# A change to a kernel

A Trainium2 kernel in raw Bass. Each change is traced through the code before it is run; then its result is given, and at the end why.

## The inputs

From the reference program:

~~~python
kernel_name = 'mk_flamingo_gated_d2_seqx_r4_a7a548'
~~~

The reference program's inputs, by name, type and shape:

~~~text
x: float32 [16, 256, 256]
ctx_1024: float32 [16, 256, 256]
g_xattn: float32 [2]
g_ffn: float32 [2]
L0_xattn_igate_w: float32 [8, 768]
L0_xattn_igate_b: float32 [8]
L0_xattn_fgate_w: float32 [8, 768]
L0_xattn_fgate_b: float32 [8]
L0_xattn_ln_scale: float32 [256]
L0_ffn_W_fc: float32 [1024, 256]
L0_ffn_b_fc: float32 [1024]
L0_ffn_A_fc: float32 [16, 256]
L0_ffn_B_fc: float32 [1024, 16]
L0_ffn_W_proj: float32 [256, 1024]
L0_ffn_b_proj: float32 [256]
L0_ffn_A_proj: float32 [16, 1024]
L0_ffn_B_proj: float32 [256, 16]
L1_xattn_Wq: float32 [256, 256]
L1_xattn_Wkv: float32 [256, 512]
L1_xattn_Wc: float32 [256, 256]
L1_ffn_router_w: float32 [256, 8]
L1_ffn_router_b: float32 [8]
L1_ffn_w1: float32 [8, 256, 512]
L1_ffn_b1: float32 [8, 512]
L1_ffn_w2: float32 [8, 512, 256]
L1_ffn_b2: float32 [8, 256]
L1_ffn_sw1: float32 [2, 256, 512]
L1_ffn_sb1: float32 [2, 512]
L1_ffn_sw2: float32 [2, 512, 256]
L1_ffn_sb2: float32 [2, 256]
~~~

## The kernel

This version passes the check below. Parts that the changes do not touch are left out, as marked.

~~~python
from contextlib import ExitStack
import numpy as np
import concourse.bass as bass
from concourse import mybir
from concourse.alu_op_type import AluOpType as ALU
F32 = mybir.dt.float32
F32R = mybir.dt.float32r
BF16 = mybir.dt.bfloat16
ACT = mybir.ActivationFunctionType
AX = mybir.AxisListType
RMAX = bass.bass_isa.ReduceOp.max
P = 128
# ... lines 13 to 21 left out
def after(engine, semaphore, value):
    if not isinstance(value, int) or value > 0:
        engine.wait_ge(semaphore, value)
# ... lines 25 to 36 left out
class Chain:
    def __init__(self, engine, semaphore, per, passed=None):
        self.engine, self.semaphore, self.per, self.passed = engine, semaphore, per, passed
    def begin(self, n):
        self.base, self.step = n * self.per, 0
    def __call__(self, instruction):
        self.step += 1
        assert self.step <= self.per
        instruction.then_inc(self.semaphore, 1)
        if self.passed is None:
            self.engine.wait_ge(self.semaphore, self.base + self.step)
        else:
            alone(self.engine, self.semaphore, self.base + self.step, self.passed)
def pipeline(engine, count, order, parts, head=3):
    offsets = [offset for _, offset in order]
    loops = (count - max(offsets) - head) // 2
    def step(n, u):
        for name, offset in order:
            if name in parts and not (isinstance(n, int) and not 0 <= n + offset < count):
                parts[name](n + offset, (u + offset) % 2)
# ... lines 57 to 63 left out
class Mlstm:
    B, S, D, H = 16, 256, 256, 8
# ... lines 66 to 68 left out
    ROWS = LO + H
class FirstInputs:
    def __init__(self, nc, ctx, sem, ctx_in, ctx_t, ln_scale, ln_s, m_dram):
        S, D, H, J = Mlstm.S, Mlstm.D, Mlstm.H, Mlstm.J
# ... lines 73 to 85 left out
class LoraWeights:
    LATE = 2
    BANKS = 4
    def __init__(self, nc, ctx, w_fc_t, rank):
        self.ctx = ctx
        def sb(name, shape, dt=F32R):
            return ctx.enter_context(nc.sbuf_tensor("b_" + name, shape, dt))
        self.R, self.D, self.FF = rank, 256, w_fc_t.shape[2]
        self.KD, self.KF = self.D // P, self.FF // P
# ... lines 95 to 103 left out
    def hold_zt(self, nc, ctx):
        self.zt_hi, self.zt_lo = [ctx.enter_context(nc.sbuf_tensor(f"b_zt_{part}", [P, self.KD, 4 * P], F32R, side="right"))
# ... lines 106 to 108 left out
        self.banks = self.ctx.enter_context(nc.psum_tensor("b_banks", [P, self.BANKS, 512], F32))
# ... lines 110 to 123 left out
        self.x, self.gates = t["x"], t["gates"]
        self.w_fc_t, self.b_fc, self.w_pr_t, self.b_pr = t["w_fc_t"], t["b_fc"], t["w_pr_t"], t["b_pr"]
        self.lora_down, self.lora_up = t["lora_down"], t["lora_up"]
class GateRows:
    HALVES = 2
    LAST = 2
    def __init__(self, nc, ctx, sem, tok_all, ident, m_dram):
        B, S, H, J = Mlstm.B, Mlstm.S, Mlstm.H, Mlstm.J
        def sb(name, shape):
            return ctx.enter_context(nc.sbuf_tensor("ar_" + name, shape, F32))
        self.N = B * H // self.HALVES
        self.gates = sb("gates", [P, 2, S])
# ... lines 136 to 145 left out
        self.tok_all, self.ident, self.m_dram = tok_all, ident, m_dram
    def part(self, tile, k):
        return tile[self.N * k:self.N * (k + 1), :]
    def place(self, queue, n, source, placed):
        H, S, LO = Mlstm.H, Mlstm.S, Mlstm.LO
        for at, dst in ((0, self.f), (LO, self.gate_i)):
            for b in range(2):
                row = H * (2 * n + b)
# ... lines 154 to 167 left out
        act.activation(small, self.part(self.size, k), ACT.Exp, scale=-1.0).then_inc(self.exp_done, 1)
        act.wait_ge(self.exp_done, k + 1)
        act.activation(small, small, ACT.Ln, bias=1.0).then_inc(self.ln_done, 1)
    def scans(self, dve, k):
        step = Chain(dve, self.scan, 2)
# ... lines 173 to 177 left out
        step(dve.scalar_tensor_tensor(out=log_f, in0=f, scalar=0.0, in1=small, op0=ALU.min, op1=ALU.subtract))
# ... lines 179 to 189 left out
        rows, done = ((self.a, self.a_done), (self.thr, self.thr_done))[i]
# ... lines 191 to 206 left out
    B, S, H, J = Mlstm.B, Mlstm.S, Mlstm.H, Mlstm.J
# ... lines 208 to 211 left out
        sem = cleared_semaphores(nc, ctx, "a_")
        first = FirstInputs(nc, ctx, sem, ctx_in, ctx_t, ln_scale, lora.ln_s, m_dram)
        rows = GateRows(nc, ctx, sem, tok_all, ident, m_dram)
# ... lines 215 to 217 left out
def mlstm_gates(nc, src, x_all, tanh_g, ident, half_neg, ctx_t, gate_w, gate_b, qt_all, rows, lora, first):
    B, S, D, H, J, LO, ROWS = Mlstm.B, Mlstm.S, Mlstm.D, Mlstm.H, Mlstm.J, Mlstm.LO, Mlstm.ROWS
    T = 2 * J
    TOK = T * P
    STEPS = B // 2
    KR = 4
    R, G = lora.R, lora.G
    with ExitStack() as ctx:
        def sb(name, shape, dt=F32):
            return ctx.enter_context(nc.sbuf_tensor("ag_" + name, shape, dt))
        def bank(name, shape):
            return ctx.enter_context(nc.psum_tensor("ag_" + name, shape, F32))
        sem = cleared_semaphores(nc, ctx, "ag_")
# ... lines 231 to 257 left out
        z_done, tz_done, qt_done, gates_done, rows_done = sem("z_done"), sem("tz_done"), sem("qt_done"), sem("gates_done"), sem("rows_done")
# ... lines 259 to 321 left out
        def _(act):
# ... lines 323 to 337 left out
            def gates(n):
# ... lines 339 to 356 left out
        def _(dve):
# ... lines 358 to 400 left out
            def split_down():
                dve.wait_ge(down_loaded, 16)
                dve.wait_ge(padded, 1)
                for c in range(lora.KD):
                    copies = lora.down[:, c, 0:3 * G].rearrange("p (g k r) -> p g k r", g=3, k=2)
                    row = down_raw[:, c:c + 1, :].broadcast_to([P, 3, R])
# ... lines 407 to 498 left out
def mlstm_heads(nc, sem, x_all, tanh_g, ident, half_neg, ctx_in, ctx_t, qt_all, m_dram, tok_all, rows, lora, first):
    B, S, D, H, DH, J = Mlstm.B, Mlstm.S, Mlstm.D, Mlstm.H, Mlstm.DH, Mlstm.J
    SCALE = float(DH) ** -0.5
    W = S + P
    R = 2
    QUAD = P // DH
    DR, CR = 8, 8
    WARM = 2
    SLOT = 2 * DH
# ... lines 508 to 511 left out
    PAIR = 2
    GROUPS = H * SLOT // P
    GH = H // GROUPS
    with ExitStack() as ctx:
        def sb(name, shape, dt=F32):
            return ctx.enter_context(nc.sbuf_tensor("a_" + name, shape, dt))
# ... lines 518 to 663 left out
        def _(dve):
# ... lines 665 to 667 left out
            def weigh(n, h):
# ... lines 669 to 672 left out
                at, banks = slice(h, h + PAIR), slice(h % QUAD, h % QUAD + PAIR)
# ... lines 674 to 818 left out
class AttnInputs:
    J, S, D, H = 2, 256, 256, 16
    FIRST = 3
    HALF, PARTS = 64, 3
# ... lines 823 to 825 left out
    def __init__(self, nc, ctx, kept, t):
        def sb(name, shape, dt=F32):
            return ctx.enter_context(nc.sbuf_tensor("c_" + name, shape, dt, side="right"))
        J, S, D = self.J, self.S, self.D
        self.ctx_t, self.parts = t["ctx_t"], (t["wq"], t["wk"], t["wv"], t["wc"])
# ... lines 831 to 839 left out
    def place(self, queue, split, parts, part, dst, placed):
        for r in range(self.PARTS):
            for k in range(2):
                if parts[r] == part:
                    row = self.HALF * k + r
                    queue.dma_start(dst[row:row + self.K3 - r:self.PARTS, :, :].bitcast(F32),
                                    split[part][:, k, :].bitcast(F32)).then_inc(placed, 16)
    def place_minus(self, queue, dst, placed):
        for k in range(2):
            row = self.HALF * k + self.K3
            queue.dma_start(dst[row:row + 2, :, :].bitcast(F32), self.minus[:]).then_inc(placed, 16)
def phase_lora_ffn(nc, x_all, tanh_g, ident, half_neg, passed, lora, attn):
    D, FF, G, WIDE = lora.D, lora.FF, lora.G, lora.WIDE
    T = 4
    TOK = T * P
    CHUNKS = x_all.shape[1] // T
    KD, KF = D // P, FF // P
    HR = 3
    GR = 2
    EARLY = 5
    LAST = T - 1
    HT = lora.late_hn.shape[1]
    with ExitStack() as ctx:
        def sb(name, shape, dt=F32):
            return ctx.enter_context(nc.sbuf_tensor("b_" + name, shape, dt))
        def bank(name, shape):
            return ctx.enter_context(nc.psum_tensor("b_" + name, shape, F32))
        sem = cleared_semaphores(nc, ctx, "b_")
# ... lines 868 to 871 left out
        zt_hi, zt_lo = lora.zt_hi, lora.zt_lo
# ... lines 873 to 885 left out
        z_done, zt_done, zt_hi_done, zt_lo_done = sem("z_done"), sem("zt_done"), sem("zt_hi_done"), sem("zt_lo_done")
# ... lines 887 to 904 left out
        S = attn.S
# ... lines 906 to 1284 left out
class RoutedRows:
    TILES = 4
    EARLY = 3
    E, KD, FF = 8, 2, 512
    def __init__(self, nc, ctx, router_w, w1_in):
        def sb(name, shape, dt=F32R):
            return ctx.enter_context(nc.sbuf_tensor("d_" + name, shape, dt))
# ... lines 1292 to 1294 left out
        self.rw = sb("rw", [P, self.KD, 2, self.E])
        self.e_hi = [sb(f"e_hi{u}", [P, self.KD * self.FF]) for u in range(2)]
        self.banks = [ctx.enter_context(nc.psum_tensor(f"d_bank{i}", [P, 512], F32)) for i in range(self.EARLY)]
        self.zt_hi, self.zt_lo = [[self.tokens(u, part) for u in range(2)] for part in range(2)]
    def tokens(self, u, part):
        return self.e_hi[u][:].rearrange("p (k c t) -> p k c t", k=2, c=self.KD)[:, part]
def phase_attention(nc, x_all, ident, half_neg, attn, routed):
    B, S, D, H = 16, 256, 256, 16
# ... lines 1303 to 1308 left out
    QUAD = P // OSLOT
    QUADS = H // QUAD
    R = 3
# ... lines 1312 to 1317 left out
    with ExitStack() as ctx:
        def sb(name, shape, dt=F32):
            return ctx.enter_context(nc.sbuf_tensor("c_" + name, shape, dt))
        sem = cleared_semaphores(nc, ctx, "c_")
        ctx_t, w_hi, w_lo, minus, c_raw, ct_hi, ct_lo, z = attn.ctx_t, attn.w_hi, attn.w_lo, attn.minus, attn.c_raw, attn.ct_hi, attn.ct_lo, attn.z
        stats, mean_var, rstd = sb("stats", [P, J, 6]), sb("mean_var", [P, J, 2]), sb("rstd", [P, J])
        zt_hi, zt_lo = sb("zt_hi", [P, 2, S], F32R), sb("zt_lo", [P, 2, S], F32R)
# ... lines 1325 to 1335 left out
        def pb(name, shape):
            return ctx.enter_context(nc.psum_tensor("c_" + name, shape, F32))
# ... lines 1338 to 1357 left out
        z_done, zt_done, zt_hi_done, zt_lo_done = sem("z_done"), sem("zt_done"), sem("zt_hi_done"), sem("zt_lo_done")
# ... lines 1359 to 1377 left out
        def _(sync):
# ... lines 1379 to 1393 left out
            def place_maxima(n):
                sync.wait_ge(m_row_done, n + 1)
                for k in range(2):
                    row = HALF * k + K3
# ... lines 1398 to 1530 left out
        def _(dve):
# ... lines 1532 to 1593 left out
            def routed_lo(r):
                dve.wait_ge(d_zt_hi_done, r + 1)
                dve.tensor_tensor(routed.zt_lo[r], d_zt_ps[r], routed.zt_hi[r], ALU.subtract).then_inc(d_zt_lo_done, 1)
# ... lines 1597 to 1652 left out
        def _(pe):
# ... lines 1654 to 1671 left out
            def project_q(n):
                pe.wait_ge(zt_lo_done, n + 1)
# ... lines 1674 to 1701 left out
            def turn_max(n):
                pe.wait_ge(m_tok_done, n + 1)
                pe.wait_ge(zt_lo_done, min(n + 3, FIRST))
# ... lines 1705 to 1844 left out
def moe_sizes(x_all, router_w, w2_in):
    class S:
        D, E, NE, FF = 256, router_w.shape[2], w2_in.shape[0], w2_in.shape[2] * P
        TILES = x_all.shape[1]
        T = 2
        TOK = T * P
        CHUNKS = TILES // T
        KD, KF = D // P, FF // P
        TOP = 2
        ROWS = (TILES + T) * P
# ... lines 1855 to 1858 left out
def phase_moe(nc, x_all, tanh_g, ident, half_neg, passed, routed, router_w, router_b, w1_in, b1_in, w2_in, b2_in, out):
    S = moe_sizes(x_all, router_w, w2_in)
    z_rows = nc.dram_tensor("d_z_rows", [(S.E + 1) * S.ROWS, S.D], F32, kind="Internal").ap()
    y_rows = nc.dram_tensor("d_y_rows", [S.PAIR_TILES * S.TOK, S.D], F32, kind="Internal").ap()
    zt_kept = nc.dram_tensor("d_zt_kept", [S.CHUNKS, P, 2, S.KD * S.TOK], F32, kind="Internal").ap()
    with ExitStack() as ctx:
        def sb(name, shape, dt=F32):
            return ctx.enter_context(nc.sbuf_tensor("d_" + name, shape, dt))
        sem = cleared_semaphores(nc, ctx, "d_")
        class M:
            prob = sb("prob", [P, S.TILES, S.TOP])
            pos = sb("pos", [P, S.TILES, S.TOP], mybir.dt.int32)
            count = sb("count", [P, S.E])
# ... lines 1872 to 1883 left out
            banks = routed.banks + [ctx.enter_context(nc.psum_tensor(f"d_bank{i}", [P, 512], F32)) for i in range(routed.EARLY, 8)]
            z_in_loaded = [sem(f"z_in_loaded{u}") for u in range(2)]
            e_loaded = [sem(f"e_loaded{u}") for u in range(2)]
        route = moe_route(nc, S, M, ctx, sem, x_all, tanh_g, ident, half_neg, routed, w1_in, router_b, b1_in, w2_in, z_rows, zt_kept)
        experts = moe_experts(nc, S, M, ctx, sem, route, ident, passed, w1_in, w2_in, b2_in, z_rows, y_rows, zt_kept)
        combine = moe_combine(nc, S, M, sem, route, experts, x_all, tanh_g, zt_kept, y_rows, out)
# ... lines 1890 to 1911 left out
        def _(pe):
            route.tensor(pe, experts.turn_pe)
            experts.tensor(pe)
            combine.tensor(pe)
def moe_route(nc, S, M, ctx, sem_of, x_all, tanh_g, ident, half_neg, routed, w1_in, router_b, b1_in, w2_in, z_rows, zt_kept):
    E, NE, KD, KF, FF, D, T, TOK, TOP = S.E, S.NE, S.KD, S.KF, S.FF, S.D, S.T, S.TOK, S.TOP
    TILES, CHUNKS = S.TILES, S.CHUNKS
    HR, GR = 3, 4
    NR = 4
    ZR = 6
# ... lines 1922 to 1924 left out
    GT = 4 * T
    GROUPS = TILES // GT
    PER_STEP = GT
# ... lines 1928 to 1930 left out
    def sb(name, shape, dt=F32):
        return ctx.enter_context(nc.sbuf_tensor("dr_" + name, shape, dt))
    def sem(name):
        return sem_of("r_" + name)
    MID = CHUNKS // 2
    def z_tile(i):
        return routed.z[:, i, :] if i < routed.TILES else z[:, i - routed.TILES, :]
    TURNED_AT = (None, None, 4, 5, 6, 7)
    def tokens_at(u, part):
        if u < 2:
            return routed.tokens(u, part)
        return M.w2_hi[:, TURNED_AT[u], KD * part:KD * part + KD, :]
    def turned_all(engine, u):
        engine.wait_ge(zt_stored[u], 32 * ((CHUNKS - 1 - u) // ZR + 1))
        engine.wait_ge(gates_done, CHUNKS)
# ... lines 1946 to 1953 stand in the diff
    above = sb("above", [P, 2, P], BF16)
    stats = sb("stats", [P, PT, 6])
    mean_var, rstd = [sb(f"mean_var{u}", [P, PT, 2]) for u in range(NR)], [sb(f"rstd{u}", [P, PT]) for u in range(NR)]
    gates, top = sb("gates", [P, GT, E]), sb("top", [P, GT, 8])
    top_i, top_f = sb("top_i", [P, GT, 8], mybir.dt.uint32), sb("top_f", [P, GT, TOP])
    pick = sb("pick", [P, GT, TOP, E])
    both = [sb(f"both{u}", [P, GT + 1, E], BF16) for u in range(2)]
    row, row_k = sb("row", [P, GT, E]), sb("row_k", [P, GT, TOP, E])
# ... lines 1962 to 1970 left out
    tab = sb("tab", [1, 2, S.PAIR_TILES])
    zero1 = sb("zero1", [P, E])
    pad_i = sb("pad_i", [1, E + 1], I32)
# ... lines 1974 to 1989 stand in the diff
    y_done, x_added = sem("y_done"), sem("x_added")
    scattered = [sem(f"scattered{i}") for i in range(2)]
    zt_stored, zt_loaded = [sem(f"zt_stored{u}") for u in range(ZR)], [sem(f"zt_loaded{u}") for u in range(2)]
# ... lines 1993 to 1999 left out
    def on_sync(sync):
        for dst, src in ((b1[:], b1_in), (rb[:], router_b.partition_broadcast(P))):
            sync.dma_start(dst, src).then_inc(small_loaded, 16)
# ... lines 2003 to 2008 left out
        def keep(r):
            sync.wait_ge(zt_lo_done, r + 1)
            for k, part in enumerate((zt_hi, zt_lo)):
                sync.dma_start(zt_kept[r, :, k], part[r % ZR][:].rearrange("p c t -> p (c t)").bitcast(F32)).then_inc(zt_stored[r % ZR], 16)
        def load(n):
            sync.wait_ge(zt_stored[n % ZR], 32 * (n // ZR + 1))
# ... lines 2015 to 2017 left out
        def clear_rows(some):
            sync.wait_ge(zeros_set, 1)
            sync.wait_ge(pads_done, 2)
            for e in some:
                row = sync.value_load(pad_i[:, e:e + 1], min_val=0, max_val=(E + 1) * S.ROWS - TOK)
                sync.dma_start(z_rows[bass.ds(row, TOK), :].rearrange("(t p) d -> p t d", p=P), zeros[:]).then_inc(padded, 16)
# ... lines 2024 to 2041 left out
        at = [sync.value_load(M.tiles_at[:, 1, u:u + 1], min_val=0, max_val=(E + 1) * S.ROWS - TOK) for u in range(2)]
# ... lines 2043 to 2045 left out
        for u in range(2):
            sync.dma_start(M.z_in[u][:], z_rows[bass.ds(at[u], TOK), :].rearrange("(t p) d -> p t d", p=P)).then_inc(M.z_in_loaded[u], 16)
        for u in range(ZR):
            sync.wait_ge(zt_stored[u], 32 * ((CHUNKS - 1 - u) // ZR + 1))
    def on_gpsimd(pool):
        def rstds(q):
            pool.wait_ge(mv_done, PT * (q + 1))
            pool.tensor_scalar(rstd[q % NR][:], mean_var[q % NR][:, :, 1], LN_EPS, None, ALU.add).then_inc(var_eps, 1)
            pool.wait_ge(var_eps, q + 1)
            pool.tensor_tensor(rstd[q % NR][:], rstd[q % NR][:], half_neg[:, 0:PT], ALU.pow).then_inc(rstd_done, 1)
        def scatter(i):
            group, place = i // GT, i % GT
            if place == 0:
                pool.wait_ge(pos_done, group + 1)
            apart = 5 * place // 2 if group == GROUPS - 1 else place
            pool.wait_ge(gelu_hi, KF * (2 * group + 3) + apart)
            for k in range(TOP):
                at = TOP * i + k
                pool.indirect_dma_start(z_rows, bass.IndirectOffsetOnAxis(ap=pos_i[:, at:at + 1], axis=0), z_tile(i),
# ... lines 2065 to 2070 stand in the diff
            pool.memset(both[u][:], 0.0)
        rstds(1)
        pool.iota(expert[:], pattern=[[1, E]], base=0, channel_multiplier=0, allow_small_or_imprecise_dtypes=True)
        pool.iota(M.count[:], pattern=[[S.ROWS, E]], base=0, channel_multiplier=0, allow_small_or_imprecise_dtypes=True)
# ... lines 2075 to 2086 left out
    def on_scalar(act, turn_experts):
        def turn(r):
            act.wait_ge(zt_done, r + 1)
            after(act, zt_stored[r % ZR], 32 * (r // ZR))
            after(act, gates_done, r - ZR + 1)
            if ZR <= r < ZR + DIRECT:
                act.wait_ge(hid_done, KF * (r - ZR + 1))
            act.activation(zt_hi[r % ZR][:], zt_ps[r % 2][:], ACT.Copy).then_inc(zt_hi_done, 1)
        def hidden(n, m):
            act.wait_ge(hid_done, n * KF + m + 1)
            after(act, gelu_lo, n * KF + m + 1 - GR)
            if m == 0:
# ... lines 2099 to 2104 stand in the diff
            if e in TURNED_AT:
                turned_all(act, TURNED_AT.index(e))
            if e == 2:
                act.wait_ge(hid_done, (CHUNKS - 1) * KF)
            if e == 3:
                act.wait_ge(hid_done, CHUNKS * KF)
            act.activation(M.w2_hi[:, e], M.w2_lo[:, e].bitcast(F32), ACT.Copy).then_inc(split_hi, 1)
        def split_first(u):
            act.wait_ge(M.e_loaded[u], 16)
            turned_all(act, u)
            act.activation(M.e_bias[u][:], M.e_raw[u][:, KD * FF:KD * FF + KF], ACT.Copy).then_inc(first_hi, 1)
            act.activation(M.e_hi[u][:], M.e_raw[u][:, 0:KD * FF], ACT.Copy).then_inc(first_hi, 1)
        act.sem_inc(zt_hi_done, 2)
# ... lines 2118 to 2123 stand in the diff
            for m in range(KF):
                if m % 2 == 0 and 2 * h + 2 + m // 2 < CHUNKS:
# ... lines 2126 to 2131 stand in the diff
                    split_first(FIRST_TILES[h, m])
        turn_experts(act)
        split(2)
        act.wait_ge(diff_done, GROUPS)
        act.activation(den[:], diff[:], ACT.Exp).then_inc(exp_done, 1)
        split(3)
    def on_vector(dve, turn_experts):
        def sums(q, some):
            for t in some:
# ... lines 2141 to 2153 left out
        def turn(r):
            dve.wait_ge(zt_hi_done, r + 1)
            dve.tensor_tensor(zt_lo[r % ZR][:], zt_ps[r % 2][:], zt_hi[r % ZR][:], ALU.subtract).then_inc(zt_lo_done, 1)
        def hidden(n, m):
            dve.wait_ge(gelu_hi, n * KF + m + 1)
            dve.wait_ge(gelu_full, n * KF + m + 1)
            dve.tensor_tensor(g_lo[n % 2][:, m, :], g_full[:, m % GR, :], g_hi[n % 2][:, m, :], ALU.subtract).then_inc(gelu_lo, 1)
        def output(n):
# ... lines 2162 to 2174 stand in the diff
            for t in range(GT):
                ins = dve.max_index(top_i[:, t, :], top[:, t, :], gates[:, t, :])
            step(ins)
        def mark(g):
            step(dve.tensor_copy(top_f[:], top_i[:, :, 0:TOP]))
            dve.tensor_tensor(diff[:, GT * g:GT * (g + 1)], top[:, :, 1:2].rearrange("p t a -> p (t a)"),
                              top[:, :, 0:1].rearrange("p t a -> p (t a)"), ALU.subtract).then_inc(diff_done, 1)
            step(dve.tensor_tensor(pick[:], expert[:].rearrange("p (a b e) -> p a b e", a=1, b=1).broadcast_to([P, GT, TOP, E]),
                                   top_f[:].rearrange("p t (k a) -> p t k a", a=1).broadcast_to([P, GT, TOP, E]), ALU.is_equal))
            after(dve, rank_done, g - 1)
            dve.tensor_tensor(both[g % 2][:, 0:GT, :], pick[:, :, 0, :], pick[:, :, 1, :], ALU.add).then_inc(both_done, 1)
        def rank(g):
            after_pick.begin(g)
            dve.wait_ge(rank_done, g + 1)
            after_pick(dve.tensor_tensor(row[:], rank_ps[g % 2][:, 0:GT, :],
                                         M.count[:].rearrange("p (a e) -> p a e", a=1).broadcast_to([P, GT, E]), ALU.add))
            after_pick(dve.tensor_tensor(M.count[:], M.count[:], rank_ps[g % 2][:, GT, :], ALU.add))
            after_pick(dve.tensor_tensor(row_k[:], pick[:], row[:].rearrange("p t (a e) -> p t a e", a=1).broadcast_to([P, GT, TOP, E]), ALU.mult))
            here = pos_all[:, GT * g:GT * (g + 1), :]
            after_pick(dve.tensor_reduce(here, row_k[:], AX.X, ALU.add))
            dve.tensor_copy(pos_i[:, TOP * GT * g:TOP * GT * (g + 1)], here.rearrange("p t k -> p (t k)")).then_inc(pos_done, 1)
        chain = Chain(dve, last, 48)
        chain.begin(0)
        def count_tiles():
            dve.tensor_copy(pad_i[:, 0:E], M.count[0:1, :]).then_inc(pads_done, 1)
            dve.tensor_copy(pad_i[:, E:E + 1], base[0:1, E:E + 1]).then_inc(pads_done, 1)
            chain(dve.tensor_scalar(cnt[:], expert[:], float(S.ROWS), None, ALU.mult))
            chain(dve.tensor_tensor(cnt[:], M.count[:], cnt[:], ALU.subtract))
            chain(dve.tensor_scalar(tiles[:], cnt[:], 1.0 / TOK, (TOK - 1.0) / TOK - 0.5 + 0.5 / TOK, ALU.mult, ALU.add))
            chain(dve.tensor_scalar(tiles[:], tiles[:], ROUND, ROUND, ALU.add, ALU.subtract))
            chain(dve.tensor_copy(ends[:, 0:1], zero1[:, 0:1]))
            chain(dve.tensor_tensor_scan(ends[:, 1:E + 1], tiles[:], zero1[:], 0.0, ALU.add, ALU.add))
        def mark_tiles():
# ... lines 2208 to 2210 left out
            chain(dve.scalar_tensor_tensor(out=base[:, 0:E], in0=ends[:, 0:E], scalar=-float(TOK), in1=base[:, 0:E], op0=ALU.mult, op1=ALU.add))
# ... lines 2212 to 2217 left out
        def place_tiles(some):
            for e in some:
                if e > 0:
                    dve.tensor_tensor(tab[:, 0, :], tab[:, 0, :], past[:, e, :], ALU.add)
                    dve.tensor_tensor(pos_all[:], pos_all[:], past_region[:, e], ALU.subtract)
                chain(dve.scalar_tensor_tensor(out=tab[:, 1, :], in0=past[:, e, :], scalar=base_step[0:1, e:e + 1], in1=tab[:, 1, :],
                                               op0=ALU.mult, op1=ALU.add))
        def write_tables():
            dve.tensor_copy(M.pos[:], pos_all[:])
            chain(dve.scalar_tensor_tensor(out=past[:, 0, :], in0=tile_no[0:1, :], scalar=-float(TOK), in1=past[:, E - 1, :], op0=ALU.mult, op1=ALU.mult))
            chain(dve.tensor_tensor(tab[:, 1, :], tab[:, 1, :], past[:, 0, :], ALU.add))
# ... lines 2229 to 2236 left out
        def prepare_biases():
            dve.tensor_scalar(M.half_tanh[:], tanh_g[:, 3:4], 1.0 / (NE - E), None, ALU.mult).then_inc(ready, 1)
# ... lines 2239 to 2242 left out
        dve.sem_inc(zt_lo_done, 2)
# ... lines 2244 to 2250 left out
        dve.tensor_tensor(w2_lo[:], w2_raw, w2_hi[:], ALU.subtract).then_inc(ready, 1)
        for h in range(CHUNKS):
            for m in range(KF):
                if m == 0 and 2 * h + 2 < CHUNKS:
                    turn(2 * h + 2)
                if m == 2 and 2 * h + 3 < CHUNKS:
                    turn(2 * h + 3)
                if m == 1 and PT * (h + 2) < TILES:
# ... lines 2259 to 2264 stand in the diff
                    if m == 2:
                        choose(h // 2)
                    if m == 3:
                        mark(h // 2)
                if m == 3 and h % 2 == 0 and 1 <= h // 2 <= GROUPS:
# ... lines 2270 to 2294 left out
    def on_tensor(pe, turn_experts):
        def turn(r):
            pe.wait_ge(z_done, T * (r + 1))
            after(pe, zt_lo_done, r - 1)
            for t in range(T):
# ... lines 2300 to 2317 stand in the diff
            out = rank_ps[g % 2]
            pe.matmul(out[:, 0:GT + 1, :], above[:, 0, :], both[g % 2][:], start=True, stop=False)
            for t in range(GT):
                mm = pe.matmul(out[:, t + 1:GT + 1, :], above[:, 1, :],
                               both[g % 2][:, t:t + 1, :].broadcast_to([P, GT - t, E]), start=False, stop=(t == GT - 1))
            mm.then_inc(rank_done, 1)
        def hidden(n, m):
            if m == 0:
                if n < DIRECT:
                    pe.wait_ge(zt_lo_done, n + 1)
# ... lines 2328 to 2330 left out
            tokens = (zt_hi[n], zt_lo[n]) if n < DIRECT else (zt_in[n % 2][:, 0], zt_in[n % 2][:, 1])
            multiply(hid_bank(n, m), m, tokens)
        def multiply(bank, m, tokens):
            cols = slice(m * P, (m + 1) * P)
            for c in range(KD):
                mm = three_passes(pe, bank[:, 0:TOK], (w1_hi[:, c, cols], w1_lo[:, c, cols]),
                                  (tokens[0][:, c, :], tokens[1][:, c, :]), c == 0, c == KD - 1)
            mm.then_inc(hid_done, 1)
        def hidden_late(n, u):
            pe.wait_ge(zt_loaded[u], 8 * (n - u) + (16 - 16 * ((DIRECT + 1 - u) // 2)))
            for m in range(KF):
                if isinstance(n, int) and n == MID:
                    if m < HR:
# ... lines 2344 to 2349 stand in the diff
        def output(n, u):
            pe.wait_ge(gelu_lo, KF * n + KF)
            if isinstance(n, int) and n <= MID:
                if n == 0:
                    pe.wait_ge(ready, 3)
                if n == MID:
                    pe.wait_ge(pos_done, GROUPS)
# ... lines 2357 to 2361 left out
            for t in range(T):
                cols = slice(t * P, (t + 1) * P)
                for m in range(KF):
                    mm = three_passes(pe, y[:, t, :], (g_hi[u][:, m, cols], g_lo[u][:, m, cols]),
                                      (w2_hi[:, m, :], w2_lo[:, m, :]), m == 0, m == KF - 1)
# ... lines 2367 to 2383 stand in the diff
                output(h - 1, (h - 1) % 2)
        hidden_late(MID, MID % 2)
        rank(GROUPS - 1)
        output(MID - 1, (MID - 1) % 2)
# ... lines 2388 to 2407 left out
def moe_experts(nc, S, M, ctx, sem_of, route, ident, passed, w1_in, w2_in, b2_in, z_rows, y_rows, zt_kept):
    E, KD, KF, FF, D, T, TOK = S.E, S.KD, S.KF, S.FF, S.D, S.T, S.TOK
    HR, AHEAD = 4, 2
    ORDER = (("load_w", 3), ("begin", 1), ("split_w", 2), ("load", 4), ("turn_in", 2), ("first", 1), ("second", 0))
    def sem(name):
        return sem_of("e_" + name)
    def one(name, shape, dt=F32):
        return ctx.enter_context(nc.sbuf_tensor(f"de_{name}", shape, dt))
    def sb(name, shape, dt=F32):
        return [one(f"{name}{u}", shape, dt) for u in range(2)]
# ... lines 2418 to 2424 stand in the diff
    g_full, g_hi, g_lo = M.g_full, M.g_hi, M.g_lo
    hid = M.banks[0:HR]
    zt_ps = [M.banks[4 + u][:].rearrange("p (c t) -> p c t", c=KD) for u in range(2)]
    y_ps = [M.banks[6 + u][:].rearrange("p (t d) -> p t d", t=T) for u in range(2)]
# ... lines 2429 to 2433 left out
    zt_done, zt_hi_done, zt_lo_done = sem("zt_done"), sem("zt_hi_done"), sem("zt_lo_done")
    bias_loaded, bias_shared = sem("bias_loaded"), sem("bias_shared")
# ... lines 2436 to 2445 left out
    def turn_act(act, i=0, u=0):
        act.wait_ge(zt_done, i + 1)
        after(act, hid_done, KF * (i - 1))
        act.activation(zt_hi[u][:], zt_ps[u], ACT.Copy).then_inc(zt_hi_done, 1)
    def turn_dve(dve, i=0, u=0):
        dve.wait_ge(zt_hi_done, i + 1)
        dve.tensor_tensor(zt_lo[u][:], zt_ps[u], zt_hi[u][:], ALU.subtract).then_inc(zt_lo_done, 1)
    def turn_pe(pe, i=0, u=0):
        after(pe, zt_lo_done, i - 1)
# ... lines 2455 to 2458 left out
        for t in range(T):
            for c in range(KD):
                mm = pe.transpose(zt_ps[u][:, c, t * P:(t + 1) * P], z[u][:, t, c * P:(c + 1) * P], ident[:])
        mm.then_inc(zt_done, 1)
    def on_sync(sync):
        def load_w(i, u):
            if prepared(i):
                return
            if isinstance(i, int) and i < 2 * AHEAD:
                sync.wait_ge(route.split_lo, E)
# ... lines 2469 to 2474 left out
        def store(i, u):
# ... lines 2476 to 2479 left out
            if isinstance(i, int) and i == AHEAD:
                sync.dma_start(s1_raw, w1_in[S.NE - 1, :, 0:KD * FF].rearrange("p (c f) -> p c f", c=KD)).then_inc(last_loaded, 16)
                load_kept(0)
            if isinstance(i, int) and i == LAST_TILE - 2:
                sync.wait_ge(last_lo, 1)
                sync.dma_start(s2_raw, w2_in[S.NE - 1]).then_inc(last_loaded, 16)
            sync.wait_ge(y_copied, i + 1)
# ... lines 2487 to 2493 stand in the diff
            if prepared(i):
                return
            alone(pool, w_loaded[u], before_last(i, u), passed)
# ... lines 2497 to 2499 left out
        def load(i, u):
            if prepared(i):
                return
            alone(pool, zt_done, i - 1, passed)
            row = pool.value_load(M.tiles_at[:, 1, bass.ds(i, 1)], min_val=0, max_val=(E + 1) * S.ROWS - TOK)
            pool.dma_start(z[u][:], z_rows[bass.ds(row, TOK), :].rearrange("(t p) d -> p t d", p=P)).then_inc(z_loaded[u], 16)
# ... lines 2506 to 2516 stand in the diff
                pool.tensor_tensor(out_bias[:, e, :], out_bias[:, e, :], shared, ALU.add).then_inc(bias_shared, 1)
        pipeline(pool, S.PAIR_TILES, ORDER, {"split_w": split_w, "load": load})
    def on_scalar(act):
# ... lines 2520 to 2522 left out
        def gelu(i, u, m):
            act.wait_ge(hid_done, KF * i + m + 1)
            after(act, gelu_lo, KF * (i - 1) + m + 1)
            if m == 0:
                if prepared(i):
                    act.wait_ge(route.gelu_lo, KF * S.CHUNKS)
                    act.wait_ge(route.y_done, S.CHUNKS - 1 + i)
# ... lines 2530 to 2534 left out
        def first(i, u):
            for m in range(1, KF):
                gelu(i, u, m)
            if isinstance(i, int) and i == LAST_TILE - 1:
                act.wait_ge(last_loaded, 16)
                act.activation(M.s1_hi[:], s1_raw, ACT.Copy).then_inc(last_hi, 1)
        pipeline(act, S.PAIR_TILES, ORDER, {"begin": begin, "turn_in": turn_in, "first": first})
        act.wait_ge(last_loaded, 32)
        act.activation(M.s2_hi[:], s2_raw, ACT.Copy).then_inc(last_hi, 1)
    def on_vector(dve):
# ... lines 2545 to 2564 left out
        def second(i, u):
# ... lines 2566 to 2569 left out
            if isinstance(i, int) and i == 0:
                dve.wait_ge(bias_shared, S.NE)
            e = dve.value_load(M.tiles_at[:, 0, bass.ds(i, 1)], min_val=0, max_val=E - 1)
            dve.tensor_tensor(ys[u][:], y_ps[u], out_bias[:, bass.ds(e, 1), :].broadcast_to([P, T, D]), ALU.add).then_inc(y_copied, 1)
# ... lines 2574 to 2576 left out
    def on_tensor(pe):
# ... lines 2578 to 2587 left out
        def begin(i, u):
            pe.wait_ge(zt_lo_done, i + 1)
            if prepared(i):
                pe.wait_ge(route.split_lo, E)
# ... lines 2592 to 2597 left out
        def second(i, u):
            e = pe.value_load(M.tiles_at[:, 0, bass.ds(i, 1)], min_val=0, max_val=E - 1)
            if prepared(i):
                pe.wait_ge(route.split_lo, E + 2)
                pe.wait_ge(route.x_added, S.CHUNKS - 1 + i)
# ... lines 2603 to 2617 left out
def moe_combine(nc, S, M, sem_of, route, experts, x_all, tanh_g, zt_kept, y_rows, out):
    E, NE, KD, KF, FF, D, T, TOK, TOP = S.E, S.NE, S.KD, S.KF, S.FF, S.D, S.T, S.TOK, S.TOP
    CHUNKS = S.CHUNKS
# ... lines 2621 to 2623 left out
    def sem(name):
        return sem_of("c_" + name)
# ... lines 2626 to 2628 left out
    rows = [M.w2_lo[:, u].bitcast(F32) for u in range(RR)]
# ... lines 2630 to 2665 left out
    def on_scalar(act):
        act.wait_ge(experts.gelu_lo, KF * S.PAIR_TILES)
        act.wait_ge(experts.y_done, S.PAIR_TILES)
        for n in range(CHUNKS):
            for m in range(KF):
# ... lines 2671 to 2674 left out
                act.activation(g_full[:, m % GR, :], hid[m % HR][:, 0:TOK], ACT.Gelu, bias=b1[:, NE - 1, m:m + 1]).then_inc(gelu_full, 1)
                act.activation(g_hi[n % 2][:, m, :], hid[m % HR][:, 0:TOK], ACT.Gelu, bias=b1[:, NE - 1, m:m + 1]).then_inc(gelu_hi, 1)
    def on_vector(dve):
        chain = Chain(dve, prob_done, 4)
        chain.begin(0)
        def probabilities():
            second = M.prob[:, :, 1:2].rearrange("p t a -> p (t a)")
            first = M.prob[:, :, 0:1].rearrange("p t a -> p (t a)")
            dve.wait_ge(route.exp_done, 1)
# ... lines 2684 to 2692 left out
        def weigh(n):
            dve.wait_ge(gathered[n % RR], 16 * T * TOP * (n // RR + 1))
            for k in range(TOP):
                if k > 0:
                    dve.wait_ge(weighed, T * (TOP * n + k))
                for t in range(T):
                    xs = x_all[:, T * n + t, :]
                    dve.scalar_tensor_tensor(out=xs, in0=rows[n % RR][:, t * TOP + k, :], scalar=M.prob[:, T * n + t, k:k + 1], in1=xs,
                                             op0=ALU.mult, op1=ALU.add).then_inc(weighed, 1)
        def outputs(n):
# ... lines 2703 to 2705 left out
            dve.scalar_tensor_tensor(out=xs, in0=y[n % 2], scalar=M.half_tanh[:, 0:1], in1=xs, op0=ALU.mult,
                                     op1=ALU.add).then_inc(x_added, 1)
# ... lines 2708 to 2766 left out
def flamingo_kernel(nc, t, out, phases="ABCD"):
    with ExitStack() as ctx:
        x_all = ctx.enter_context(nc.sbuf_tensor("x_all", [P, 32, 256], F32))
        tanh_g = ctx.enter_context(nc.sbuf_tensor("tanh_g", [P, 4], F32))
        ident = ctx.enter_context(nc.sbuf_tensor("ident", [P, P], F32))
        half_neg = ctx.enter_context(nc.sbuf_tensor("half_neg", [P, 8], F32))
        passed = ctx.enter_context(nc.semaphore("passed"))
        common = (nc, x_all, tanh_g, ident, half_neg, passed)
        with ExitStack() as attn_ctx, ExitStack() as lora_ctx:
# ... lines 2776 to 2780 left out
            routed = RoutedRows(nc, ctx, t["router_w"], t["w1"])
# ... lines 2782 to 2832 left out
~~~

## The check

Each version is built for the chip and then run in the instruction-level simulator with its race detector on. The run must end, and the outputs must be finite and agree with the reference within bounds. A version can fail by a data race, a semaphore race, a deadlock, NaN or inf, wrong values, a read of memory that it has not written, or a refusal by the build. The simulator fills memory that was never written with NaN and refuses most reads of bytes that still belong to an earlier tile.

## Change 1, to the kernel above

~~~diff
--- before.py
+++ after.py
@@ -1946,8 +1946,7 @@
     zt_hi, zt_lo = [tokens_at(u, 0) for u in range(ZR)], [tokens_at(u, 1) for u in range(ZR)]
     zt_in = [M.w2_hi[:, 2 + u].rearrange("p m d -> p (m d)").rearrange("p (k c t) -> p k c t", k=2, c=KD) for u in range(2)]
     w1_hi, w1_lo = routed.w1_hi, routed.w1_lo
-    rw_both = [routed.rw[:, c].rearrange("p k e -> p (k e)") for c in range(KD)]
-    rw_hi = [routed.rw[:, c, 0, :] for c in range(KD)]
+    rw_wide, logits = sb("rw_wide", [P, KD, P], F32R), sb("logits", [P, TOK])
     rb = sb("rb", [P, E])
     b1 = M.b1
     expert = sb("expert", [P, E])
@@ -1974,16 +1973,20 @@
     with nc.sbuf_tensor("dr_z", [P, TILES - routed.TILES, D], F32) as z:
         w2_raw = z[:, TILES - 2 * PT:TILES - PT, :]
     zt_ps = [M.banks[4 + u][:].rearrange("p (c t) -> p c t", c=KD) for u in range(2)]
+    logits_ps = [M.banks[i][:, 0:TOK] for i in (3, 6)]
+    flipped = [ps.rearrange("p (t k) -> p t k", t=T) for ps in logits_ps]
     route_ps = [M.banks[i][:].rearrange("p (t e) -> p t e", e=E) for i in (3, 6)]
     def hid_bank(n, m):
         return M.banks[(n * KF + m) % HR] if isinstance(n, int) and n < MID else M.banks[m]
     def y_bank(n, u):
         return M.banks[7 if isinstance(n, int) and n < MID else 6 + u][:].rearrange("p (t d) -> p t d", t=T)
-    gates_ps, rank_ps = [bank[:, 0:2 * GT].rearrange("p (t k) e -> p t k e", k=2) for bank in route_ps], [bank[:, 256 // E:] for bank in route_ps]
+    rank_ps = [bank[:, TOK // E:] for bank in route_ps]
     small_loaded, shared_loaded, ready = sem("small_loaded"), sem("shared_loaded"), sem("ready")
     pool_ready, act_ready = sem("pool_ready"), sem("act_ready")
     stats_done, mv_done, var_eps, rstd_done = sem("stats_done"), sem("mv_done"), sem("var_eps"), sem("rstd_done")
     z_done, zt_done, zt_hi_done, zt_lo_done = sem("z_done"), sem("zt_done"), sem("zt_hi_done"), sem("zt_lo_done")
+    rw_clear, rw_ready, logits_done, logits_kept = sem("rw_clear"), sem("rw_ready"), sem("logits_done"), sem("logits_kept")
+    gates_taken = sem("gates_taken")
     gates_done, both_done, rank_done, pos_done, pos_kept = sem("gates_done"), sem("both_done"), sem("rank_done"), sem("pos_done"), sem("pos_kept")
     route, ranked = sem("route"), sem("ranked")
     hid_done, gelu_hi, gelu_full, gelu_lo = sem("hid_done"), sem("gelu_hi"), sem("gelu_full"), sem("gelu_lo")
@@ -2065,6 +2068,9 @@
                                         None).then_inc(scattered[2 * i // TILES], 16)
         pool.sem_inc(var_eps, 1)
         pool.sem_inc(rstd_done, 1)
+        pool.memset(rw_wide[:].bitcast(F32), 0.0).then_inc(rw_clear, 1)
+        pool.wait_ge(rw_clear, 1)
+        pool.tensor_copy(rw_wide[:, :, 0:2 * E], routed.rw[:].rearrange("p c k e -> p c (k e)")).then_inc(rw_ready, 1)
         pool.memset(above[:], 1.0).then_inc(pool_ready, 1)
         pool.memset(zeros[:], 0.0).then_inc(zeros_set, 1)
         for u in range(2):
@@ -2099,6 +2105,10 @@
                 after(act, y_done, n - 1)
             act.activation(g_full[:, m % GR, :], hid_bank(n, m)[:, 0:TOK], ACT.Gelu, bias=b1[:, E, m:m + 1]).then_inc(gelu_full, 1)
             act.activation(g_hi[n % 2][:, m, :], hid_bank(n, m)[:, 0:TOK], ACT.Gelu, bias=b1[:, E, m:m + 1]).then_inc(gelu_hi, 1)
+        def keep_logits(r):
+            act.wait_ge(logits_done, r + 1)
+            after(act, gates_done, r)
+            act.activation(logits[:], logits_ps[r % 2], ACT.Copy).then_inc(logits_kept, 1)
         def split(e):
             group = [e in experts for experts in LOADED].index(True)
             act.wait_ge(weights_loaded[group], 32)
@@ -2118,6 +2128,7 @@
         act.wait_ge(small_loaded, 32)
         for m in range(2):
             hidden(0, m)
+        keep_logits(0)
         act.wait_ge(shared_loaded, 16)
         act.activation(w2_hi[:], w2_raw, ACT.Copy).then_inc(act_ready, 1)
         for h in range(CHUNKS):
@@ -2126,6 +2137,8 @@
                     turn(2 * h + 2 + m // 2)
                 if h >= 1 or m >= 2:
                     hidden(h, m)
+                if m % 2 == 0 and 2 * h + 1 + m // 2 < CHUNKS:
+                    keep_logits(2 * h + 1 + m // 2)
                 if (h, m) in SPLITS:
                     split(SPLITS[h, m])
                 if (h, m) in FIRST_TILES:
@@ -2162,13 +2175,16 @@
             dve.wait_ge(y_done, n + 1)
             xs = x_all[:, T * n:T * (n + 1), :]
             dve.scalar_tensor_tensor(out=xs, in0=y_bank(n, n % 2), scalar=M.half_tanh[:, 0:1], in1=xs, op0=ALU.mult, op1=ALU.add).then_inc(x_added, 1)
-        step, after_pick = Chain(dve, route, 6), Chain(dve, ranked, 4)
+        def take_gates(r):
+            at = T * r % GT
+            dve.wait_ge(gates_done, r + 1)
+            parts = flipped[r % 2][:, :, 0:2 * E].rearrange("p t (k e) -> p t e k", k=2)
+            dve.tensor_reduce(gates[:, at:at + T, :], parts, AX.X, ALU.add).then_inc(gates_taken, 1)
+        step, after_pick = Chain(dve, route, 5), Chain(dve, ranked, 4)
         def choose(g):
             step.begin(g)
-            dve.wait_ge(gates_done, GT // T * (g + 1))
-            step(dve.tensor_tensor(gates[:], gates_ps[g % 2][:, :, 1, :],
-                                   rb[:].rearrange("p (a e) -> p a e", a=1).broadcast_to([P, GT, E]), ALU.add))
-            step(dve.tensor_tensor(gates[:], gates_ps[g % 2][:, :, 0, :], gates[:], ALU.add))
+            dve.wait_ge(gates_taken, GT // T * (g + 1))
+            step(dve.tensor_tensor(gates[:], gates[:], rb[:].rearrange("p (a e) -> p a e", a=1).broadcast_to([P, GT, E]), ALU.add))
             for t in range(GT):
                 ins = dve.max(top[:, t, :], gates[:, t, :])
             step(ins)
@@ -2259,6 +2275,8 @@
                     norm(h + 2)
                 if h >= 1 or m >= 2:
                     hidden(h, m)
+                if m % 2 == 0 and 2 * h + m // 2 < CHUNKS:
+                    take_gates(2 * h + m // 2)
                 if m == 2 and PT * (h + 3) < TILES:
                     stats_part(h + 3)
                 if h % 2 == 1 and h // 2 < GROUPS:
@@ -2300,18 +2318,18 @@
                 for c in range(KD):
                     mm = pe.transpose(zt_ps[r % 2][:, c, t * P:(t + 1) * P], z_tile(T * r + t)[:, c * P:(c + 1) * P], ident[:])
             mm.then_inc(zt_done, 1)
+        def logits_part(r):
+            pe.wait_ge(zt_lo_done, r + 1)
+            after(pe, gates_taken, r - 1)
+            for part in (zt_hi, zt_lo):
+                for c in range(KD):
+                    mm = pe.matmul(logits_ps[r % 2], rw_wide[:, c, :], part[r % ZR][:, c, :],
+                                   start=(part is zt_hi and c == 0), stop=(part is zt_lo and c == KD - 1))
+            mm.then_inc(logits_done, 1)
         def gates_part(r):
-            pe.wait_ge(zt_lo_done, r + 1)
-            g = T * r // GT
-            if T * r % GT == 0:
-                after(pe, pos_done, g - 1)
+            pe.wait_ge(logits_kept, r + 1)
             for t in range(T):
-                cols = slice(t * P, (t + 1) * P)
-                out = gates_ps[g % 2][:, T * r % GT + t]
-                for c in range(KD):
-                    pe.matmul(out.rearrange("p k e -> p (k e)"), zt_hi[r % ZR][:, c, cols], rw_both[c], start=(c == 0), stop=False)
-                for c in range(KD):
-                    mm = pe.matmul(out[:, 0, :], zt_lo[r % ZR][:, c, cols], rw_hi[c], start=False, stop=(c == KD - 1))
+                mm = pe.transpose(flipped[r % 2][:, t, :], logits[:, t * P:(t + 1) * P], ident[:])
             mm.then_inc(gates_done, 1)
         def rank(g):
             pe.wait_ge(both_done, g + 1)
@@ -2344,6 +2362,7 @@
                         pe.wait_ge(gelu_hi, MID * KF - (MID * KF - 1 - m) % HR)
                     else:
                         pe.wait_ge(pos_done, GROUPS - 1)
+                        pe.wait_ge(gates_taken, CHUNKS)
                 else:
                     pe.wait_ge(gelu_hi, KF * n + (m + 1 - KF))
                 multiply(M.banks[m], m, (zt_in[u][:, 0], zt_in[u][:, 1]))
@@ -2367,17 +2386,20 @@
             mm.then_inc(y_done, 1)
         pe.sem_inc(zt_done, 2)
         pe.sem_inc(hid_done, routed.EARLY)
-        gates_part(0)
+        pe.wait_ge(rw_ready, 1)
+        logits_part(0)
         for h in range(MID):
             for half in range(2):
                 r = 2 * h + 2 + half
                 if r < CHUNKS:
                     turn(r)
+                if r <= CHUNKS + 1:
+                    gates_part(r - 2)
                 for m in range(KF // 2 * half, KF // 2 * (half + 1)):
                     if h >= 1 or m >= routed.EARLY:
                         hidden(h, m)
-                if r <= CHUNKS:
-                    gates_part(r - 1)
+                    if m % 2 == 0 and r <= CHUNKS:
+                        logits_part(r - 1)
                 if half == 0 and h % 2 == 0 and 1 <= h // 2 <= GROUPS:
                     rank(h // 2 - 1)
             if h >= 1:
@@ -2418,7 +2440,7 @@
     z, w_raw, w_hi, w_lo, bias = M.z_in, M.e_raw, M.e_hi, M.e_lo, M.e_bias
     zt_hi, zt_lo = sb("zt_hi", [P, KD, TOK], F32R), sb("zt_lo", [P, KD, TOK], F32R)
     ys = sb("ys", [P, T, D])
-    out_bias = one("out_bias", [P, S.NE, D])
+    out_bias, shared_bias = one("out_bias", [P, E, D]), ys[1]
     last_raw = one("last_raw", [P, KD * FF])
     s1_raw, s2_raw = last_raw[:].rearrange("p (c f) -> p c f", c=KD), last_raw[:].rearrange("p (m d) -> p m d", m=KF)
     first_kept = one("first_kept", [P, 2 * KD * TOK], F32R)
@@ -2487,7 +2509,9 @@
             sync.dma_start(y_rows[bass.ds(i * TOK, TOK), :].rearrange("(t p) d -> p t d", p=P), ys[u][:]).then_inc(stored[u], 16)
         for u in range(2):
             sync.wait_ge(M.z_in_loaded[u], 16)
-        sync.dma_start(out_bias[:], b2_in.rearrange("e d -> (e d)").partition_broadcast(P).rearrange("p (e d) -> p e d", e=S.NE)).then_inc(bias_loaded, 16)
+        for dst, some in ((out_bias, b2_in[0:E, :]), (shared_bias, b2_in[E:S.NE, :])):
+            rows = some.rearrange("e d -> (e d)").partition_broadcast(P).rearrange("p (e d) -> p e d", d=D)
+            sync.dma_start(dst[:], rows).then_inc(bias_loaded, 16)
         pipeline(sync, S.PAIR_TILES, ORDER, {"load_w": load_w, "second": store})
     def on_gpsimd(pool):
         def split_w(i, u):
@@ -2506,11 +2530,11 @@
             if isinstance(i, int) and i == AHEAD:
                 share_bias()
         def share_bias():
-            shared = out_bias[:, E, :]
-            pool.wait_ge(bias_loaded, 16)
-            for e in range(E + 1, S.NE):
-                pool.tensor_tensor(shared, shared, out_bias[:, e, :], ALU.add).then_inc(bias_shared, 1)
-                pool.wait_ge(bias_shared, e - E)
+            shared = shared_bias[:, 0, :]
+            pool.wait_ge(bias_loaded, 32)
+            for e in range(1, S.NE - E):
+                pool.tensor_tensor(shared, shared, shared_bias[:, e, :], ALU.add).then_inc(bias_shared, 1)
+                pool.wait_ge(bias_shared, e)
             pool.tensor_scalar(shared, shared, 1.0 / (S.NE - E), None, ALU.mult).then_inc(bias_shared, 1)
             pool.wait_ge(bias_shared, S.NE - E)
             for e in range(E):
~~~

### Trace

1. Hunks in order.
 - Route tiles: `rw_both`/`rw_hi` go. `rw_wide` [P,2,128] F32R and `logits` [P,256] F32 come.
 - PSUM views: `logits_ps` takes columns 0:256 of banks 3 and 6, and `flipped` views the same bytes. `rank_ps` stays at column 256 on. `gates_ps` goes.
 - Semaphores: `rw_clear`, `rw_ready`, `logits_done`, `logits_kept`, `gates_taken`.
 - Pool: memset and copy into `rw_wide`.
 - ACT: `keep_logits(r)` and its calls.
 - DVE: `take_gates(r)` and its calls; `choose` reduced; Chain 6 to 5.
 - PE: `logits_part` added, `gates_part` turned into transposes, `after(pe, pos_done, g - 1)` removed, a `gates_taken` wait in `hidden_late`, loop order changed.
 - Experts: `out_bias` shrinks to E rows, `shared_bias` is `ys[1]`, two bias DMAs, `share_bias` reindexed.

2. Sizes: 32 tiles, T=2, TOK=256, CHUNKS=16, MID=8, KF=4, GT=8, GROUPS=4, E=8. New SBUF is 1024 B for `rw_wide` and 1024 B for `logits`; `out_bias` gives back (NE-E)·1024 B. Growth is small.

3. Is `rw_wide` complete before PE reads it? Pool clears it, waits `rw_clear` 1, copies 16 columns, and raises `rw_ready`; PE runs `pe.wait_ge(rw_ready, 1)` before `logits_part(0)`. Both Pool operands are in SBUF. Every byte is written.

4. Are the values right? The stationary operand has hi in columns 0..7, lo in 8..15 and zeros beyond. The four matmuls add zt_hi and zt_lo against both. Output rows 0..15 hold the two parts and the rest are zero. Two 128×128 fp32 transposes give tokens on partitions, and `parts` reduces over k. Adding `rb` completes the gate. The extra lo·lo term only adds accuracy.

5. Chain count: `choose` has three steps (bias, max, max_index) and `mark` has two (top_f, pick). Five equals the new constant.

6. Single `logits` buffer: `keep_logits(r)` waits `gates_done` r, so transposes of r-1 have finished reading. `gates_part(r)` waits `logits_kept` r+1, so it overwrites the bank after ACT has read it. `logits_part(r)` waits `gates_taken` r-1, meaning `take_gates(r-2)`, the previous user of that bank's low columns, is finished. Columns 0:256 are guarded.

7. Deadlock? PE: logits 0; turn 2, gates 0, logits 1; turn 3, gates 1, logits 2. ACT: keep 0; turn 2, keep 1 (needs gates_done 1, logits_done 2); turn 3, keep 2. DVE: turn 2, take 0; turn 3, take 1. `logits_part(2)` needs zt_lo_done 3 (DVE's starting 2 plus turn 2) and gates_taken 1. All advance. At h=7, gates 14, logits 15, gates 15 run, and r=17 issues no further logits. DVE takes 14 and 15 at h=7, so `gates_taken` reaches 16 for `hidden_late`. No cycle appears.

8. `gates` reuse: `take_gates(4)` at h=2 follows `choose(0)` at h=1, whose last step waits on max_index. `choose(0)` waits `gates_taken` 4. Ordered.

9. Shared bias: `b1[:, E]` and `b1[:, NE-1]` with a separate last expert suggest NE-E=2, matching `ys[1]`'s T=2. Bias increments are (NE-E-1)+1+E = NE. DVE's `second(0)` waits `bias_shared` NE before any later write of `ys[1]`. Two DMAs give 32, and the wait is for 32. Closed.

10. Now the banks. Old groups alternated: gates of group g used bank g%2, and reuse by g+2 waited `pos_done` g+1, which covers DVE's `rank(g)`. That wait is gone, and logits now alternate by chunk, r%2. Does anything keep PE out of bank 3 while DVE reads `rank_ps[0]` there?
 PE at h=2: turn 6, gates 4, hidden(2,0), logits 5, hidden(2,1), `rank(0)` (bank 3), turn 7, gates 5, hidden(2,2), `logits_part(6)`. The last writes `logits_ps[0]`, bank 3, all 128 partitions. Its waits are zt_lo_done 7 (DVE turn 6, at h=2, m=0) and gates_taken 5 (`take_gates(4)`, also h=2, m=0).
 DVE's `rank(0)` waits `rank_done` 1 and then reads `rank_ps[0][:, 0:GT, :]` and `[:, GT, :]` in bank 3. Its call site falls under the condition `m == 3 and h % 2 == 0`, the body being left out, so it is at h=2, m=3. Neither PE wait reaches that far.

11. Could another wait order them? `gates_part(5)` waits ACT's `logits_kept` 6. ACT's gelu waits reach `gelu_lo` only four slots back: for index 10, 7. PE's `hidden(2,2)` waits are partly unseen, but printed bank use (HR=3) concerns gelu reads. Next, `gates_part(6)` at h=3 writes bank 3 after `logits_kept` 7, again without `pos_done`. `pos_done` now appears on PE only in `hidden_late` and at output MID. Nothing printed orders DVE's rank reads against the writes of `gates_part(6)`.

12. A second place: PE's `rank(0)` writes bank 3 while DVE's `take_gates(4)` may be reading `flipped[0]` there. `rank(0)` waits `both_done` 1, from `mark(0)` at h=1, and `logits_part(5)` before it waits only `gates_taken` 4, that is `take_gates(3)`. `take_gates(4)` is the fifth. Unordered too.

13. Do disjoint columns rescue this? The Trainium skill's PSUM page says two engines on the same bank and 32-partition quadrant collide whatever the columns, reads against reads included. All these accesses span all four quadrants. Accumulation groups themselves are safe: PE finishes each before opening another in the bank, and clearing bits leaves rank data alone.

14. Weighing: values, counts, waits for the low columns and the bias aliasing hold. The removed `pos_done` guard leaves repeated PE-write/DVE-read pairs in banks 3 and 6 unordered from h=2 on, before any output exists. The forecast is a PSUM bank conflict; the remaining doubt is whether these column-disjoint accesses are reported.

Verdict before the run: it fails with a data race (chance of passing: 20 in 100).

### Result

The version failed with a data race.

~~~text
PsumBankConflict: PSUM bank conflict (core 0): PE WRITE(d_bank3) and the earlier DVE READ(d_bank3) both use PSUM bank 3, partitions 0-31, and nothing orders them: the earlier instruction is DVE instruction #1264 and engine PE is only synchronized with DVE instructions through #1260.
Prior Instruction I-12857 : DVE TensorReduce wait:S[d_r_gates_done]>=5 out=[dt.float32@dr_gates_set:[[64, 128], [1, 16]]] in=[dt.float32@d_bank3_set:[[512, 128], [128, 2], [1, 8], [8, 2]]] op=AluOpType.add axis=AxisListType.X  update:S[d_r_gates_taken]++1
Current Instruction I-14234 :  PE Matmult wait:S[d_r_both_done]>=1 out=[dt.float32@d_bank3_set+256:[[512, 128], [1, 72]]] in=[dt.bfloat16@dr_both0_set:[[72, 128], [1, 72]], dt.bfloat16@dr_above_set:[[256, 128], [1, 128]]] start_tensor_calc=True stop_tensor_calc=False tile_size=(128, 128) tile_position=(0, 0) 
~~~

## Trying a fix

Step 12 found it: I-14234 is `rank(0)` writing `d_bank3_set+256` after `d_r_both_done` 1; I-12857, DVE #1264, is `take_gates(4)`, `d_r_gates_done` 5, outside PE's horizon #1260. Giving logits bank 3 and ranks bank 6 also closes steps 10 and 11.

~~~diff
--- before.py
+++ after.py
@@ -1974,7 +1974,7 @@
         w2_raw = z[:, TILES - 2 * PT:TILES - PT, :]
     zt_ps = [M.banks[4 + u][:].rearrange("p (c t) -> p c t", c=KD) for u in range(2)]
-    logits_ps = [M.banks[i][:, 0:TOK] for i in (3, 6)]
+    logits_ps = [M.banks[i][:, 0:TOK] for i in (3, 3)]
     flipped = [ps.rearrange("p (t k) -> p t k", t=T) for ps in logits_ps]
-    route_ps = [M.banks[i][:].rearrange("p (t e) -> p t e", e=E) for i in (3, 6)]
+    route_ps = [M.banks[i][:].rearrange("p (t e) -> p t e", e=E) for i in (6, 6)]
     def hid_bank(n, m):
         return M.banks[(n * KF + m) % HR] if isinstance(n, int) and n < MID else M.banks[m]
@@ -2321,5 +2321,5 @@
         def logits_part(r):
             pe.wait_ge(zt_lo_done, r + 1)
-            after(pe, gates_taken, r - 1)
+            after(pe, gates_taken, r)
             for part in (zt_hi, zt_lo):
                 for c in range(KD):
~~~

Bank 3 now passes from logits to copy, transposes and `take_gates`; waiting for `gates_taken` r protects its reuse. In bank 6, `both_done` g+1 follows DVE's `rank(g-1)` reads. The late waits still cover both banks. The tighter wait needs DVE at the same h and m, whose hidden input PE has already issued, so no cycle appears. Left-out DVE waits and a hidden second fault remain the risks; a pass is likely. Chance of passing: 80 in 100.

The patched version passed the check.

The pass bears out the split of the two banks and the absence of a deadlock; the patched version was not run on a chip, and no line was tested alone. It cures the fault. What it gives up is the alternation of logits between two banks: `logits_part(r)` can no longer overlap `take_gates(r - 1)`. Ranks lose nothing, since `both_done` already ordered their reuse. The printed lines show no further place to mend.

## Why change 1 failed

The deciding rule is on the Trainium skill's PSUM page: two engines on one bank and quadrant collide whatever the columns.

Before the change, gates alternated by group. Group 0's reads in bank 3 ended in `choose(0)`, ahead of the `both_done` increment that `rank(0)` waits for, and group 1's gates lay in bank 6. Alternating by chunk broke that pairing.

On a chip. Harm would come whenever the accesses overlap in time: error 1004, with reads mostly wrong. Not run on a chip.

The trace in hindsight. Step 12 decided it, though the trace treats it as the second place. Step 13 supplied the bank rule.

Step 14 is false for the reported pair: "The removed `pos_done` guard leaves repeated PE-write/DVE-read pairs". That wait stood before gates writes and never ordered `rank(0)` after `take_gates(4)`; chunk alternation caused the pair. The same holds for step 11's pair with `gates_part(6)`: chunk 6 is in group 1, for which the old `after(pe, pos_done, g - 1)` waited for nothing, and its gates then lay in bank 6.

The doubt whether column-disjoint accesses are reported is settled: they are. Step 11's pair, DVE's rank read against `gates_part(6)`, follows from the code, but no run reported it. The trace passes over a pair in bank 6: PE's `rank(1)` comes after `logits_part(9)` with only `hidden(4, 1)` between them, and no printed line makes it wait for `logits_kept` 10, so ACT's `keep_logits(9)` may still be reading. The patched version has none of these pairs, since ranks and logits no longer share a bank.

Step 9's NE-E=2 was a guess. Steps 10 and 11 leaned partly on left-out lines.

To carry over. When a change alters how data alternates between PSUM banks that another product shares, pair every access with every other engine's accesses to the same bank and quadrant, reads against reads and disjoint columns included, and check which increment each wait really covers.
